# A change to a kernel

A Trainium2 kernel in raw Bass. Each change is traced through the code before it is run; then its result is given, and at the end why.

## The inputs

From the reference program:

~~~python
kernel_name = 'mk_xattn_ffn_d2_seqx_r8_4e3fd6'
~~~

The reference program's inputs, by name, type and shape:

~~~text
x: float32 [4, 512, 128]
ctx_1024: float32 [4, 77, 128]
L0_xattn_Wq: float32 [128, 128]
L0_xattn_bq: float32 [128]
L0_xattn_Wk: float32 [128, 128]
L0_xattn_bk: float32 [128]
L0_xattn_Wv: float32 [128, 128]
L0_xattn_bv: float32 [128]
L0_xattn_Wo: float32 [128, 128]
L0_xattn_bo: float32 [128]
L0_ffn_W1: float32 [512, 128]
L0_ffn_b1: float32 [512]
L0_ffn_W2: float32 [128, 512]
L0_ffn_b2: float32 [128]
L1_xattn_Wq: float32 [128, 128]
L1_xattn_bq: float32 [128]
L1_xattn_Wk: float32 [128, 128]
L1_xattn_bk: float32 [128]
L1_xattn_Wv: float32 [128, 128]
L1_xattn_bv: float32 [128]
L1_ffn_w_gate: int32 [384, 128]
L1_ffn_w_up: int32 [384, 128]
L1_ffn_w_down: int32 [128, 384]
~~~

## The kernel

This version passes the check below. Parts that the changes do not touch are left out, as marked.

~~~python
from contextlib import ExitStack
import numpy as np
import concourse.bass as bass
from concourse import mybir
F32 = mybir.dt.float32
F32R = mybir.dt.float32r
BF16 = mybir.dt.bfloat16
I32 = mybir.dt.int32
ALU = mybir.AluOpType
ACT = mybir.ActivationFunctionType
AX = mybir.AxisListType
P = 128
B, S, D = 4, 512, 128
TILES = S // P
KV = 77
H, HD = 16, 8
KP = 80
G = 4
HG = H // G
GK = HG * KP
CH = H * KP // P
HALF = CH // 2
V_CHUNKS = (range(0, 3), range(3, HALF))
GROUP_FROM = {0: 0, 2: 1, HALF: 2, HALF + 2: 3}
WARM = 15
ACT_TILES = 2
QSLOTS = 3
KC = 2 * GK + P
VW = 2 * HG * (HD + 1)
F0 = 512 // P
F1 = 384 // P
EPS = 1e-5
NEG = -1e30
QSCALE = 1.0 / 127.0
FIRST = {"ident": P, "wq0x3": G * 96, "bq0x3": G, "wq0": P, "bq0": 1}
EARLY = {"wk0": G * 96, "bk0": G, "headmask": HG, "ctxp": B * 240}
LATE = {"wv0": P, "bv0": 1, "wo0": P, "w1": 512, "w2": 512, "b1": F0, "wk1": P, "wq1": P, "wv1": P,
        "bk1": 1, "bq1": 1, "vmask": CH * 8}
MASKS = {"ident16": P, "masks": GK, "maskt": CH * 78}
ROWS = {"bo0": P, "b2": P, "bv1": P}
INTS = {"gate": 384, "up": 384, "down": 384}
def columns(widths):
    at, out = 0, {}
    for name, w in widths.items():
        out[name] = slice(at, at + w)
        at += w
    return out, at
class Ring:
    def __init__(self, banks, full, freed, keys):
        self.banks, self.full, self.freed = banks, full, freed
        self.at = {k: n for n, k in enumerate(keys)}
        assert len(self.at) == len(keys)
    def bank(self, key):
        return self.banks[self.at[key] % len(self.banks)]
    def full_sem(self, key):
        return self.full[self.at[key] % len(self.banks)]
    def freed_sem(self, key):
        return self.freed[self.at[key] % len(self.banks)]
    def claim(self, eng, key):
        n = self.at[key] // len(self.banks)
        if n:
            eng.wait_ge(self.freed_sem(key), n)
    def wait_full(self, eng, key):
        eng.wait_ge(self.full_sem(key), self.at[key] // len(self.banks) + 1)
    def wait_taken(self, eng, key):
        eng.wait_ge(self.freed_sem(key), self.at[key] // len(self.banks) + 1)
def tensor_steps():
    u = [("s", 0, t, g) for t, g in s_units()]
    s = [("xT", 0, 0), ("k0",), ("q0",)] + u[:3] + [("xT", 0, 1)] + u[3:7] + [("q", 1)] + u[7:]
    s += [("xT", 0, 2), ("m", 0)]
    s += mix(0)
    s += mix(1)
    s += mix(2)
    s += mix(3)
    a = av_units(3)
    s += [("oT", 2)] + a[:2] + [("y", 0, 2)] + a[2:5] + [("xT", 1, 0)] + a[5:]
    s += [("h", 0), ("oT", 3), ("xT", 1, 1), ("y", 1, 0), ("h", 1), ("y", 0, 3), ("xT", 1, 2), ("y", 1, 1),
          ("h", 2), ("xT", 2, 0), ("xT", 1, 3), ("sim", 0), ("y", 1, 2), ("xT", 2, 1), ("h", 3), ("pT", 0),
          ("sim", 1), ("y", 1, 3), ("y", 2, 0), ("xT", 2, 2), ("pT", 1), ("sim", 2), ("y", 2, 1), ("xT", 2, 3),
          ("pT", 2), ("sim", 3), ("y", 2, 2), ("xT", 3, 0), ("xT", 3, 1), ("gu", 0), ("pT", 3), ("y", 2, 3),
          ("gu", 1), ("y", 3, 0), ("xT", 3, 2), ("gu", 2), ("xT", 3, 3), ("y", 3, 1), ("gu", 3), ("y", 3, 2),
          ("y", 3, 3)]
    return s
def norm_order():
    return [(0, b) for b in range(B)] + [(1, 0), (1, 1), (1, 2), (2, 0), (1, 3), (2, 1), (2, 2), (2, 3),
                                         (3, 0), (3, 1), (3, 2), (3, 3)]
def av_units(b):
    return [("av", b, t, u) for t in range(TILES) for u in range(2)]
def mix(b):
    p = [("p", b, c) for c in range(CH)]
    s = [("s", b + 1, t, g) for t, g in s_units()] if b + 1 < B else []
    a = av_units(b - 1) if b else [("v0", vb, u) for vb in range(B) for u in range(2)]
    def some(queue, n):
        out = queue[:n]
        del queue[:n]
        return out
    def only(there, *steps):
        return list(steps) if there else []
    if b == 0:
        out = some(a, 1) + some(p, 2) + some(a, 3) + [("q", 2)]
        for n in (3, 3, 3, 3, 3):
            out += some(s, n) + some(p, 1)
        return out + s + some(a, 1) + some(p, 1) + [("m", 1)] + some(a, 1) + some(p, 1) + a + p
    out = some(p, 2) + only(b >= 2, ("oT", b - 2)) + only(b == 1, ("xT", 0, 3))
    out += some(a, 1) + only(b == 3, ("gamma",)) + some(p, 1) + some(s, 3)
    out += some(a, 1) + only(b == 1, ("q", 3)) + only(b >= 2, ("y", 0, b - 2)) + some(p, 1) + some(s, 3)
    out += some(a, 1) + only(b == 3, ("k1",)) + some(p, 1) + some(s, 3)
    out += some(a, 1) + some(p, 1) + some(s, 3) + some(p, 1) + some(s, 2)
    out += some(a, 1) + some(p, 1) + some(s, 2) + some(a, 1) + some(p, 1)
    out += only(b + 1 < B, ("m", b + 1)) + some(a, 1) + some(p, 1) + a
    out += only(b == 3, ("kq",), ("bq",), ("v1",))
    return out
def s_units():
    return [(t, g) for t in range(TILES) for g in range(G)]
# ... lines 115 to 138 left out
def build(nc, x, first, early, masks, late, rows, ints, selector, out):
# ... lines 140 to 148 left out
    with ExitStack() as ctx:
        def sb(name, shape, dt=F32):
            return ctx.enter_context(nc.sbuf_tensor(name, shape, dt))
        def sem(name):
            return ctx.enter_context(nc.semaphore(name))
        def ring(name, n, keys):
            banks = [ctx.enter_context(nc.psum_tensor(f"{name}{i}", [P, 512], F32)) for i in range(n)]
            return Ring(banks, [sem(f"{name}_full{i}") for i in range(n)], [sem(f"{name}_freed{i}") for i in range(n)], keys)
        tk, sk, ek = ring_keys(steps)
        T = ring("turn", 2, tk)
        SR = ring("score", 3, sk)
        ER = ring("exp", 3, ek)
        fw = sb("first_sb", [P, fn])
        ew = sb("early_sb", [P, en])
        lw = sb("late_sb", [P, ln_])
        rw = sb("rows_sb", [P, rn])
        iw = sb("ints_sb", [P, inn], I32)
        E = {n: fw[:, c] for n, c in fc.items()} | {n: ew[:, c] for n, c in ec.items()}
        L = {n: lw[:, c] for n, c in lc.items()}
        R = {n: rw[:, c] for n, c in rc.items()}
        mw = sb("masks_sb", [P, mn], BF16)
        ident16, masks16, maskt16 = (mw[:, mc[n]] for n in ("ident16", "masks", "maskt"))
        ctxp = E["ctxp"].rearrange("p (b c) -> p b c", b=B)
        ident = E["ident"]
        w1q = sb("w1_ternary", [P, 512], F32R)
        w2q = sb("w2_ternary", [P, 512])
        gu_w = sb("gate_up_w", [P, 768], F32R)
        down_w = sb("down_w", [P, 384])
        ones = sb("ones", [P, P])
        half = sb("minus_half", [P, TILES])
        gsum = sb("abs_sums", [P, 2])
        thr = sb("threshold", [P, 4])
        kst = sb("k0_stack", [P, B, 2, KC], F32R)
        below = sb("below", [P, 512])
        vx = sb("v0_block", [P, B, CH, VW])
        k1 = sb("k1T", [P, B * KV])
        kq = sb("wq_k1", [P, B * KV])
        bqb = sb("bq1_columns", [P, P])
        bqk = sb("bq1_k1", [P, B * KV])
        v1 = sb("v1", [KV, B, D])
        xs = sb("x_sb", [P, B, TILES, D])
        xb = sb("x_bias", [P, B, TILES, D])
        xh = sb("x_hat", [P, B, TILES, D])
        xt = sb("x_hatT", [P, B, S])
        hi = sb("hi", [P, B, S], F32R)
        lo = sb("lo", [P, B, S], F32R)
# ... lines 195 to 203 left out
        pr = sb("probs0", [P, 2, CH, S])
# ... lines 205 to 207 left out
        m1 = sb("max1", [P, B, TILES])
# ... lines 209 to 212 left out
        sg = pr[:, 0, F0:F0 + 3]
        p1T = pr[0:KV, :, F0 + 3]
        sm = pr[:, :, F0 + 4, 0:TILES * KV].rearrange("p s (t k) -> p s t k", t=TILES)
# ... lines 216 to 220 left out
        q_in = [sem(f"q_stack_in{b}") for b in range(B)]
        out_done = sem("out_done")
        ln_stats, ln_mv, ln_ve, ln_rstd, ln_shift, ln_xh, ln_xh_pool = (
            sem(n) for n in ("ln_stats", "ln_mv", "ln_ve", "ln_rstd", "ln_shift", "ln_xhat", "ln_xhat_pool"))
        hi_done = sem("hi_done")
        bias_done = sem("bias_done")
        consts = sem("consts_done")
        kzero = sem("k_stack_zeroed")
        dprep = sem("vector_prep")
        khi_done = sem("k_hi_done")
        kfirst = sem("k_first_batch")
        krest = sem("k_other_batches")
        q0hi_done = sem("q0_hi_done")
        vones = sem("v_ones_done")
        mzero = sem("max_columns_zeroed")
        mrow_part = sem("max_rows_part")
        wq_done = sem("ternary_done")
        i_done = sem("int_weights_done")
        bq_done = sem("bq_columns_done")
        mhi_done, mhl_done = sem("max_hi_done"), sem("max_hi_lo_done")
        rs_done = sem("rsum0_done")
        sim_max, sim_sub, p1_done, s1_done, r1_done = (
            sem(n) for n in ("sim_max", "sim_shifted", "probs1_done", "sum1_done", "rsum1_done"))
        masked_first = sem("masked_first")
        half_done, cast_done = sem("minus_half_done"), sem("cast_done")
        block = ctx.enter_context(nc.Block())
        hi_order = [("q", b) for b in range(1, B)] + [("x", 1, b) for b in range(B)] + [("x", 3, b) for b in range(B)]
        norm_at = {k: n for n, k in enumerate(norm_order())}
        hi_at = {k: n + 1 for n, k in enumerate(hi_order)}
        @block.sync
        def _(sp):
            sp.dma_start(xs[:, 0], x_dram[0]).then_inc(x_in[0], 16)
            sp.dma_start(fw[:], first).then_inc(first_in, 16)
            sp.dma_start(ew[:], early).then_inc(early_in, 16)
            sp.dma_start(xs[:, 1], x_dram[1]).then_inc(x_in[1], 16)
            sp.dma_start(mw[:], masks).then_inc(masks_in, 16)
            sp.dma_start(lw[:], late).then_inc(late_in, 16)
            sp.dma_start(rw[:], rows.partition_broadcast(P)).then_inc(rows_in, 16)
# ... lines 259 to 279 left out
        def _(pe):
            def turn_x(l, b):
                key = ("xT", l, b)
                ring_ = ER if l in (0, 2) else T
                ring_.claim(pe, key)
                if l == 0 and b == 0:
                    pe.wait_ge(first_in, 16)
                pe.wait_ge(ln_xh, norm_at[l, b] + 1)
                pe.wait_ge(ln_xh_pool, norm_at[l, b] + 1)
                for t in range(TILES):
                    last = nc.tensor.transpose(ring_.bank(key)[:, t * P:(t + 1) * P], xh[:, b, t], ident)
                last.then_inc(ring_.full_sem(key), 1)
            def project_q(b):
                ER.claim(pe, ("q", b))
                ER.wait_taken(pe, ("xT", 0, b))
                nc.tensor.matmul(ER.bank(("q", b))[:], E["wq0"], xt[:, b], start=True,
                                 stop=True).then_inc(ER.full_sem(("q", b)), 1)
            def keys0():
                pe.wait_ge(early_in, 16)
                for g in range(G):
                    ER.claim(pe, ("k0", g))
                    nc.tensor.matmul(ER.bank(("k0", g))[0:96, 0:B * KV].rearrange("p (b k) -> p b k", b=B),
                                     E["wk0"][:, g * 96:(g + 1) * 96], ctxp[:, :, 0:KV],
                                     start=True, stop=True).then_inc(ER.full_sem(("k0", g)), 1)
            def queries0():
                ER.wait_taken(pe, ("xT", 0, 0))
                for g in range(G):
                    ER.claim(pe, ("q0", g))
                    nc.tensor.matmul(ER.bank(("q0", g))[0:96, :], E["wq0x3"][:, g * 96:(g + 1) * 96], xt[:, 0],
                                     start=True, stop=True).then_inc(ER.full_sem(("q0", g)), 1)
            def values0(b, u):
                key = ("v0", b, u)
                SR.claim(pe, key)
                if b == 0 and u == 0:
                    pe.wait_ge(late_in, 16)
                for n, c in enumerate(V_CHUNKS[u]):
                    off = (P * c) % KP
                    last = nc.tensor.matmul(SR.bank(key)[:, P * n:P * (n + 1)], ctxp[:, b, off:off + P],
                                            L["wv0"], start=True, stop=True)
                last.then_inc(SR.full_sem(key), 1)
            def gamma():
                SR.claim(pe, ("gamma",))
                pe.wait_ge(consts, 1)
                pe.wait_ge(dprep, 2)
                nc.tensor.matmul(SR.bank(("gamma",))[:, 0:2], ones[:], gsum[:], start=True,
                                 stop=True).then_inc(SR.full_sem(("gamma",)), 1)
            def scores(b, t, g):
                key = ("s", b, t, g)
# ... lines 328 to 341 left out
                nc.tensor.matmul(o, qst[0:96, b % QSLOTS, g, t * P:(t + 1) * P], kst[0:96, b, g // 2, kcol:kcol + GK],
                                 start=True, stop=t > 0).then_inc(*((SR.full_sem(key), 1) if t else (masked_first, 1)))
                if t == 0:
                    nc.tensor.matmul(o, ident16, masks16, start=False, stop=True).then_inc(SR.full_sem(key), 1)
            def scores_t(b, c):
                key = ("p", b, c)
# ... lines 348 to 363 left out
                nc.tensor.matmul(o[:, 0:78], ident16, maskt16[:, 78 * c:78 * c + 78],
                                 start=False, stop=True, skip_group_check=True).then_inc(ER.full_sem(key), 1)
            def turn_max(b):
                key = ("m", b)
                T.claim(pe, key)
                pe.wait_ge(mhl_done, b + 1)
                for t in range(TILES):
                    last = nc.tensor.transpose(T.bank(key)[:, t * P:(t + 1) * P], mhl[:, t], ident)
                last.then_inc(T.full_sem(key), 1)
# ... lines 373 to 391 left out
            def turn_attended(b):
                key = ("oT", b)
                T.claim(pe, key)
                for pair in range(2):
                    T.wait_taken(pe, ("av", b, pair))
                for t in range(TILES):
                    last = nc.tensor.transpose(T.bank(key)[:, t * P:(t + 1) * P], at0[:, b % 2, t], ident)
                last.then_inc(T.full_sem(key), 1)
            def output(l, b, lhs, rhs):
                key = ("y", l, b)
                T.claim(pe, key)
                n = len(rhs)
                for t in range(TILES):
                    for f in range(n):
                        last = nc.tensor.matmul(T.bank(key)[:, t * P:(t + 1) * P], lhs(f, t), rhs[f],
                                                start=f == 0, stop=f == n - 1)
                last.then_inc(T.full_sem(key), 1)
            def hidden0(b):
                T.wait_taken(pe, ("xT", 1, b))
                if b == 0:
                    pe.wait_ge(wq_done, 2)
                for f in range(F0):
                    ring_ = SR if f % 2 else ER
                    key = ("h", b, f)
                    ring_.claim(pe, key)
                    nc.tensor.matmul(ring_.bank(key)[:], w1q[:, f * P:(f + 1) * P], hi[:, b], start=True, stop=False)
                    nc.tensor.matmul(ring_.bank(key)[:], w1q[:, f * P:(f + 1) * P], lo[:, b],
                                     start=False, stop=True).then_inc(ring_.full_sem(key), 1)
            def keys1():
                SR.claim(pe, ("k1",))
                nc.tensor.matmul(SR.bank(("k1",))[:, 0:B * KV].rearrange("p (b k) -> p b k", b=B), L["wk1"],
                                 ctxp[:, :, 0:KV], start=True, stop=True).then_inc(SR.full_sem(("k1",)), 1)
            def project_keys1(key, weights):
                SR.claim(pe, key)
                SR.wait_taken(pe, ("k1",))
                nc.tensor.matmul(SR.bank(key)[:, 0:B * KV], weights, k1[:], start=True, stop=True)\
                    .then_inc(SR.full_sem(key), 1)
            def values1():
                SR.claim(pe, ("v1",))
                for b in range(B):
                    last = nc.tensor.matmul(SR.bank(("v1",))[0:KV, b * D:(b + 1) * D], ctxp[:, b, 0:KV], L["wv1"],
                                            start=True, stop=True)
                last.then_inc(SR.full_sem(("v1",)), 1)
            def sim1(b):
                key = ("sim", b)
                SR.claim(pe, key)
                ER.wait_taken(pe, ("xT", 2, b))
                if b == 0:
                    SR.wait_taken(pe, ("kq",))
                for t in range(TILES):
                    last = nc.tensor.matmul(SR.bank(key)[:, t * KV:(t + 1) * KV], xt[:, b, t * P:(t + 1) * P],
                                            kq[:, b * KV:(b + 1) * KV], start=True, stop=True)
                last.then_inc(SR.full_sem(key), 1)
            def turn_probs1(b):
                key = ("pT", b)
                ER.claim(pe, key)
                pe.wait_ge(p1_done, b + 1)
                for t in range(TILES):
                    last = nc.tensor.transpose(ER.bank(key)[0:KV, t * P:(t + 1) * P], p1[:, b % 2, t], ident)
                last.then_inc(ER.full_sem(key), 1)
            def gate_up(b):
                T.wait_taken(pe, ("xT", 3, b))
                if b == 0:
                    pe.wait_ge(i_done, 3)
                for f in range(F1):
                    for ring_, key, col in ((ER, ("gate", b, f), 0), (SR, ("up", b, f), 384)):
                        ring_.claim(pe, key)
                        w = gu_w[:, col + f * P:col + (f + 1) * P]
                        nc.tensor.matmul(ring_.bank(key)[:], w, hi[:, b], start=True, stop=False)
                        nc.tensor.matmul(ring_.bank(key)[:], w, lo[:, b], start=False, stop=True).then_inc(ring_.full_sem(key), 1)
            pe.wait_ge(consts, 1)
            for _ in range(WARM):
                nc.tensor.matmul(T.banks[0][:, 0:P], ones[:], ones[:], start=True, stop=True)
            for st in steps:
# ... lines 466 to 506 left out
                elif st[:2] == ("y", 0):
                    T.wait_taken(pe, ("oT", b))
                    output(0, b, lambda f, t: at0T[:, b % 2, t * P:(t + 1) * P], [L["wo0"]])
                elif st[:2] == ("y", 1):
# ... lines 511 to 514 left out
                elif st[:2] == ("y", 2):
                    ER.wait_taken(pe, ("pT", b))
                    if b == 0:
                        SR.wait_taken(pe, ("v1",))
# ... lines 519 to 525 left out
        def _(act):
            def x_hat(l, b):
                act.wait_ge(ln_shift, norm_at[l, b] + 1)
                for t in range(ACT_TILES):
                    last = nc.scalar.activation(xh[:, b, t], xs[:, b, t], ACT.Identity, bias=shift[:, b, t:t + 1],
                                                scale=rstd[:, b, t:t + 1])
                last.then_inc(ln_xh, 1)
            def x_hi(l, b):
                T.wait_full(act, ("xT", l, b))
                nc.scalar.activation(hi[:, b], T.bank(("xT", l, b))[:], ACT.Copy).then_inc(hi_done, 1)
            def copy_xT(l, b):
                key = ("xT", l, b)
                ring_ = ER if l in (0, 2) else T
                ring_.wait_full(act, key)
                nc.scalar.activation(xt[:, b], ring_.bank(key)[:], ACT.Copy).then_inc(ring_.freed_sem(key), 1)
            def q_hi(b):
                ER.wait_full(act, ("q", b))
                nc.scalar.activation(hi[:, b], ER.bank(("q", b))[:], ACT.Identity, bias=E["bq0"]).then_inc(hi_done, 1)
            def take_max(b):
                key = ("m", b)
                T.wait_full(act, key)
                for g in range(G):
                    last = nc.scalar.activation(qst[96:P, b % QSLOTS, g], T.bank(key)[96:P, :], ACT.Copy)
                    last.then_inc(*((T.freed_sem(key), 1) if g == G - 1 else (mrow_part, 1)))
            def copy_oT(b):
                key = ("oT", b)
                T.wait_full(act, key)
                nc.scalar.activation(at0T[:, b % 2], T.bank(key)[:], ACT.Identity,
                                     bias=L["bv0"]).then_inc(T.freed_sem(key), 1)
            def keys_hi():
                act.wait_ge(early_in, 16)
                w = B * KV
                for g in range(G):
                    key = ("k0", g)
                    ER.wait_full(act, key)
                    nc.scalar.activation(khi[:, g * w:(g + 1) * w], ER.bank(key)[0:96, 0:w], ACT.Identity,
                                         bias=E["bk0"][0:96, g:g + 1]).then_inc(khi_done, 1)
            def queries0_hi(groups):
                for g in groups:
                    ER.wait_full(act, ("q0", g))
                    nc.scalar.activation(qst[0:96, 0, g], ER.bank(("q0", g))[0:96, :], ACT.Identity,
                                         bias=E["bq0x3"][0:96, g:g + 1]).then_inc(q0hi_done, 1)
            def place_keys(groups, batches, done):
                for g in groups:
                    ER.wait_taken(act, ("k0", g))
                    src = khi[:, g * B * KV:(g + 1) * B * KV].rearrange("p (b k) -> p b k", b=B)
                    for j in range(HG):
                        col = (g % 2) * (GK + P) + j * KP
                        last = nc.scalar.activation(kst[0:96, batches, g // 2, col:col + KV], src[:, batches],
                                                    ACT.Copy, scale=E["headmask"][0:96, j:j + 1])
                last.then_inc(done, 1)
            def exp(b, c):
                key = ("p", b, c)
                ER.wait_full(act, key)
                if b >= 2 and c == 0:
                    T.wait_full(act, ("av", b - 2, 1))
                nc.scalar.activation(pr[:, b % 2, c], ER.bank(key)[:], ACT.Exp,
                                     scale=HD ** -0.5).then_inc(ER.freed_sem(key), 1)
            def relu(b):
                for f in range(0, F0, 2):
                    key = ("h", b, f)
                    ER.wait_full(act, key)
                    if b >= 2 and f == 0:
                        T.wait_full(act, ("y", 1, b - 2))
                    if b == 1 and f == 0:
                        T.wait_full(act, ("av", 3, 1))
                    nc.scalar.activation(hT[:, b % 2, f], ER.bank(key)[:], ACT.Relu,
                                         bias=L["b1"][:, f:f + 1]).then_inc(ER.freed_sem(key), 1)
            def exp1(b):
                act.wait_ge(sim_sub, b + 1)
                if b >= 2:
                    ER.wait_full(act, ("pT", b - 2))
                    act.wait_ge(s1_done, b - 1)
                nc.scalar.activation(p1[:, b % 2], sm[:, b % 2], ACT.Exp, scale=D ** -0.5).then_inc(p1_done, 1)
            def silu(b):
                for f in range(F1):
                    key = ("gate", b, f)
                    ER.wait_full(act, key)
                    n = b * F1 + f
                    if n >= 3:
                        SR.wait_taken(act, ("up", *divmod(n - 3, F1)))
                    nc.scalar.activation(sg[:, n % 3], ER.bank(key)[:], ACT.Silu,
                                         scale=QSCALE).then_inc(ER.freed_sem(key), 1)
            def copy_pT(b):
                key = ("pT", b)
                ER.wait_full(act, key)
                if b >= 2:
                    T.wait_full(act, ("y", 2, b - 2))
                nc.scalar.activation(p1T[:, b % 2], ER.bank(key)[0:KV, :], ACT.Copy).then_inc(ER.freed_sem(key), 1)
            x_hat(0, 0)
            copy_xT(0, 0)
            keys_hi()
            queries0_hi(range(0, 2))
# ... lines 619 to 626 left out
            take_max(0)
            act.wait_ge(late_in, 16)
            for b in range(B):
                for k, *n in mix(b):
                    if k == "p":
                        exp(*n)
                    elif k == "xT":
                        copy_xT(*n)
                    elif k == "q":
                        q_hi(*n)
                    elif k == "m":
                        take_max(*n)
                    elif k == "oT":
                        copy_oT(*n)
                    if k == "p" and n[1] == 7:
                        if b == 0:
                            x_hat(0, 3)
                        elif b >= 2:
                            x_hat(1, b - 2)
            copy_oT(2)
            x_hi(1, 0)
            x_hat(1, 2)
            relu(0)
            copy_oT(3)
            x_hi(1, 1)
            relu(1)
            x_hi(1, 2)
            x_hat(2, 0)
            x_hat(1, 3)
            relu(2)
            copy_xT(2, 0)
            x_hi(1, 3)
            x_hat(2, 1)
            exp1(0)
            copy_xT(2, 1)
            relu(3)
            copy_pT(0)
            x_hat(2, 2)
            exp1(1)
            copy_xT(2, 2)
            copy_pT(1)
            x_hat(2, 3)
            exp1(2)
            copy_xT(2, 3)
            copy_pT(2)
            x_hat(3, 0)
            exp1(3)
            x_hi(3, 0)
            x_hat(3, 1)
            x_hi(3, 1)
            silu(0)
            copy_pT(3)
            x_hat(3, 2)
            silu(1)
            x_hi(3, 2)
            x_hat(3, 3)
            silu(2)
            x_hi(3, 3)
            silu(3)
        @block.gpsimd
        def _(pool):
            nc.gpsimd.memset(ones[:], 1.0).then_inc(consts, 1)
            nc.gpsimd.memset(half[:], -0.5).then_inc(half_done, 1)
            nc.gpsimd.memset(kst[0:96, :, :, GK:GK + P].bitcast(F32), 0.0).then_inc(kzero, 1)
            pads = [kst[0:96, :, :, c:c + GK].bitcast(F32).rearrange("p b u (j k) -> p b u j k", k=KP)[..., KV:KP]
                    for c in (0, GK + P)]
            for b in range(B):
# ... lines 694 to 696 left out
            def rstd_of(l, b):
                n = norm_at[l, b]
                pool.wait_ge(ln_mv, n + 1)
                nc.gpsimd.tensor_scalar(ve[:, b], mv[:, b, :, 1], EPS, None, ALU.add).then_inc(ln_ve, 1)
                nc.gpsimd.tensor_scalar(nmean[:, b], mv[:, b, :, 0], -1.0, None, ALU.mult)
                pool.wait_ge(ln_ve, n + 1)
# ... lines 703 to 709 left out
            def add_bias(l, b):
                if l == 0:
                    pool.wait_ge(x_in[b], 16)
                    pool.wait_ge(rows_in, 16)
                else:
                    T.wait_taken(pool, ("y", l - 1, b))
                bias = R["bo0"] if l == 0 else R["b2"]
                nc.gpsimd.tensor_tensor(xb[:, b], xs[:, b], bias.unsqueeze(1).broadcast_to([P, TILES, D]),
                                        ALU.add).then_inc(bias_done, 1)
            def place_keys(g, batches, done):
                ER.wait_taken(pool, ("k0", g))
                src = khi[:, g * B * KV:(g + 1) * B * KV].rearrange("p (b k) -> p b k", b=B)[:, batches]
                for j in range(HG):
                    col = (g % 2) * (GK + P) + j * KP
                    last = nc.gpsimd.tensor_scalar(kst[0:96, batches, g // 2, col:col + KV], src.bitcast(F32),
                                                   E["headmask"][0:96, j:j + 1], None, ALU.mult)
                last.then_inc(done, 1)
            pool.wait_ge(half_done, 1)
            rstd_of(0, 0)
            pool.dma_start(kst[96:P].rearrange("p b u c -> p b (u c)"),
                           selector.unsqueeze(1).broadcast_to([2 * H, B, 2 * KC])).then_inc(sel_in, 16)
            nc.gpsimd.memset(mhl[:, :, 0:96], 0.0).then_inc(mzero, 1)
            rstd_of(0, 1)
# ... lines 733 to 743 left out
            pool.wait_ge(consts, 2)
            nc.gpsimd.tensor_scalar(bqb[:], bqb[:], L["bq1"], None, ALU.add).then_inc(bq_done, 1)
            for b in range(B):
                add_bias(0, b)
# ... lines 748 to 756 left out
        def _(dve):
            def ln_begin(l, b):
                n = norm_at[l, b]
                if l == 0:
                    dve.wait_ge(x_in[b], 16)
                else:
                    T.wait_taken(dve, ("y", l - 1, b))
                for t in range(TILES):
                    last = nc.vector.bn_stats(stats[:, b, t], xs[:, b, t])
                last.then_inc(ln_stats, 1)
                dve.wait_ge(ln_stats, n + 1)
                for t in range(TILES):
                    last = nc.vector.bn_aggr(mv[:, b, t], stats[:, b, t])
                last.then_inc(ln_mv, 1)
            def q_lo(b):
                dve.wait_ge(hi_done, hi_at["q", b])
                nc.vector.scalar_tensor_tensor(lo[:, b], ER.bank(("q", b))[:], E["bq0"], hi[:, b].bitcast(F32),
                                               ALU.add, ALU.subtract).then_inc(ER.freed_sem(("q", b)), 1)
            def x_lo(l, b):
                dve.wait_ge(hi_done, hi_at["x", l, b])
                nc.vector.tensor_tensor(lo[:, b], T.bank(("xT", l, b))[:], hi[:, b].bitcast(F32),
                                        ALU.subtract).then_inc(T.freed_sem(("xT", l, b)), 1)
            def keys_lo():
                dve.wait_ge(early_in, 16)
                w = B * KV
                for g in range(G):
                    dve.wait_ge(khi_done, g + 1)
                    mid = khi[32:64, g * w:(g + 1) * w]
                    nc.vector.scalar_tensor_tensor(mid, ER.bank(("k0", g))[32:64, 0:w], E["bk0"][32:64, g:g + 1],
                                                   mid.bitcast(F32), ALU.add,
                                                   ALU.subtract).then_inc(ER.freed_sem(("k0", g)), 1)
            def place_keys(g):
                ER.wait_taken(dve, ("k0", g))
                src = khi[:, g * B * KV:g * B * KV + KV]
                for j in range(HG):
                    col = (g % 2) * (GK + P) + j * KP
                    last = nc.vector.tensor_scalar(kst[0:96, 0, g // 2, col:col + KV], src.bitcast(F32),
                                                   E["headmask"][0:96, j:j + 1], None, ALU.mult)
                if g:
                    last.then_inc(kfirst, 1)
            def queries0_lo(g):
                dve.wait_ge(q0hi_done, g + 1)
                low = qst[64:96, 0, g]
                nc.vector.scalar_tensor_tensor(low, ER.bank(("q0", g))[64:96, :], E["bq0x3"][64:96, g:g + 1],
                                               low.bitcast(F32), ALU.add,
                                               ALU.subtract).then_inc(ER.freed_sem(("q0", g)), 1)
            def values0(b, u):
                key = ("v0", b, u)
# ... lines 805 to 809 left out
                for half_ in range(2):
                    c0 = half_ * HALF + cs[0]
                    vm = L["vmask"].rearrange("p (c h) -> p c h", h=8)[:, c0:c0 + len(cs)]
                    last = nc.vector.tensor_tensor(
                        vx[:, b, c0:c0 + len(cs)].rearrange("p c (h e) -> p c h e", e=HD + 1)[:, :, :, 0:HD],
                        v[:, :, 8 * half_:8 * half_ + 8], vm.unsqueeze(3).broadcast_to([P, len(cs), 8, HD]), ALU.mult)
                last.then_inc(SR.freed_sem(key), 1)
            def abs_sums():
                dve.wait_ge(late_in, 16)
                for i, name in enumerate(("w1", "w2")):
                    nc.vector.tensor_reduce(gsum[:, i:i + 1], L[name], AX.X, ALU.add,
                                            apply_absolute_value=True).then_inc(dprep, 1)
            def ternary():
                SR.wait_full(dve, ("gamma",))
# ... lines 824 to 826 left out
                nc.vector.tensor_scalar(thr[:, 2:4], g[:, 0:2], -0.5 / n, -0.5 * EPS, ALU.mult,
                                        ALU.add).then_inc(SR.freed_sem(("gamma",)), 1)
                SR.wait_taken(dve, ("gamma",))
                for i, (name, dst) in enumerate((("w1", w1q), ("w2", w2q))):
# ... lines 831 to 834 left out
                    nc.vector.scalar_tensor_tensor(dst[:], L[name], thr[:, i:i + 1], below[:], ALU.is_gt,
                                                   ALU.subtract).then_inc(wq_done, 1)
            def maxima(b, t, g):
                key = ("s", b, t, g)
                SR.wait_full(dve, key)
                s_ = SR.bank(key)[:, 0:GK].rearrange("p (h k) -> p h k", h=HG)
                nc.vector.tensor_reduce(mx[:, b, t, HG * g:HG * g + HG], s_[:, :, 0:KV], AX.X,
                                        ALU.max).then_inc(SR.freed_sem(key), 1)
            def max_parts(b):
                for u in s_units()[-3:]:
                    SR.wait_taken(dve, ("s", b, *u))
                if b:
                    T.wait_full(dve, ("m", b - 1))
                else:
                    dve.wait_ge(mzero, 1)
                nc.vector.tensor_copy(mhl[:, :, 96:96 + H].bitcast(F32R), mx[:, b]).then_inc(mhi_done, 1)
                dve.wait_ge(mhi_done, b + 1)
                nc.vector.tensor_tensor(mhl[:, :, 96 + H:P], mx[:, b], mhl[:, :, 96:96 + H],
                                        ALU.subtract).then_inc(mhl_done, 1)
            def normalise(b, pair):
                key = ("av", b, pair)
                T.wait_full(dve, key)
                v = T.bank(key)[:, 0:4 * VW].rearrange("p (h e) -> p h e", e=HD + 1)
                nc.vector.reciprocal(rs[:, b, pair], v[:, :, HD]).then_inc(rs_done, 1)
                dve.wait_ge(rs_done, 2 * b + pair + 1)
                if b >= 2:
                    T.wait_full(dve, ("oT", b - 2))
                nc.vector.tensor_tensor(at0[:, b % 2, 2 * pair:2 * pair + 2].rearrange("p t (h e) -> p (t h) e", e=HD),
                                        v[:, :, 0:HD], rs[:, b, pair].unsqueeze(2).broadcast_to([P, 32, HD]),
                                        ALU.mult).then_inc(T.freed_sem(key), 1)
            def residual(l, b):
                key = ("y", l, b)
                T.wait_full(dve, key)
                src = xs
                if l < 2:
                    dve.wait_ge(bias_done, B * l + b + 1)
                    src = xb
                y = T.bank(key)[:].rearrange("p (t d) -> p t d", t=TILES)
                if l == 2:
                    dve.wait_ge(r1_done, b + 1)
                    for t in range(TILES):
                        last = nc.vector.scalar_tensor_tensor(xs[:, b, t], y[:, t], r1[:, b, t:t + 1], xs[:, b, t],
                                                              ALU.mult, ALU.add)
                else:
                    last = nc.vector.tensor_tensor(xs[:, b], y, src[:, b], ALU.add)
                last.then_inc(T.freed_sem(key), 1)
            def relu(b):
                for f in range(1, F0, 2):
                    key = ("h", b, f)
                    SR.wait_full(dve, key)
                    if b >= 2 and f == 1:
                        T.wait_full(dve, ("y", 1, b - 2))
                    nc.vector.tensor_scalar(hT[:, b % 2, f], SR.bank(key)[:], L["b1"][:, f:f + 1], 0.0, ALU.add,
                                            ALU.max).then_inc(SR.freed_sem(key), 1)
            def keys1():
                SR.wait_full(dve, ("k1",))
                nc.vector.tensor_scalar(k1[:], SR.bank(("k1",))[:, 0:B * KV], L["bk1"], None, ALU.add)\
                    .then_inc(SR.freed_sem(("k1",)), 1)
            def copy_keys1(key, dst):
                SR.wait_full(dve, key)
                nc.vector.tensor_copy(dst[:], SR.bank(key)[:, 0:B * KV]).then_inc(SR.freed_sem(key), 1)
            def values1():
                dve.wait_ge(rows_in, 16)
                SR.wait_full(dve, ("v1",))
                nc.vector.tensor_tensor(v1[:], SR.bank(("v1",))[0:KV, :].rearrange("p (b d) -> p b d", b=B),
                                        R["bv1"][0:KV].unsqueeze(1).broadcast_to([KV, B, D]),
                                        ALU.add).then_inc(SR.freed_sem(("v1",)), 1)
            def softmax1(b):
                key = ("sim", b)
                SR.wait_full(dve, key)
                if b == 0:
                    SR.wait_taken(dve, ("bq",))
                if b >= 2:
                    dve.wait_ge(p1_done, b - 1)
                s_ = sm[:, b % 2]
                nc.vector.tensor_tensor(s_, SR.bank(key)[:, 0:TILES * KV].rearrange("p (t k) -> p t k", t=TILES),
                                        bqk[:, b * KV:(b + 1) * KV].unsqueeze(1).broadcast_to([P, TILES, KV]),
                                        ALU.add).then_inc(SR.freed_sem(key), 1)
                SR.wait_taken(dve, key)
                nc.vector.tensor_reduce(m1[:, b], s_, AX.X, ALU.max).then_inc(sim_max, 1)
                dve.wait_ge(sim_max, b + 1)
                nc.vector.tensor_tensor(s_, s_, m1[:, b].unsqueeze(2).broadcast_to([P, TILES, KV]),
                                        ALU.subtract).then_inc(sim_sub, 1)
            def sums1(b):
                dve.wait_ge(p1_done, b + 1)
                nc.vector.tensor_reduce(s1[:, b], p1[:, b % 2], AX.X, ALU.add).then_inc(s1_done, 1)
                dve.wait_ge(s1_done, b + 1)
                nc.vector.reciprocal(r1[:, b], s1[:, b]).then_inc(r1_done, 1)
            def gated(b):
                for f in range(F1):
                    key = ("up", b, f)
                    SR.wait_full(dve, key)
                    ER.wait_taken(dve, ("gate", b, f))
                    if b >= 2 and f == 0:
                        T.wait_full(dve, ("y", 3, b - 2))
                    nc.vector.scalar_tensor_tensor(hT[:, b % 2, f], SR.bank(key)[:], QSCALE * QSCALE,
                                                   sg[:, (b * F1 + f) % 3], ALU.mult, ALU.mult)\
                        .then_inc(SR.freed_sem(key), 1)
            ln_begin(0, 0)
            ln_begin(0, 1)
            keys_lo()
            place_keys(0)
# ... lines 937 to 948 left out
            for b in range(B):
                if b == 3:
                    abs_sums()
                for k, *n in mix(b):
# ... lines 953 to 964 left out
                    elif k == "k1":
                        keys1()
                    elif k == "kq":
                        copy_keys1(("kq",), kq)
                    elif k == "bq":
                        copy_keys1(("bq",), bqk)
                    elif k == "v1":
                        values1()
                    elif k == "y":
                        residual(*n)
                        ln_begin(1, n[1])
            residual(0, 2)
            ln_begin(1, 2)
            normalise(3, 0)
            x_lo(1, 0)
            normalise(3, 1)
            relu(0)
            x_lo(1, 1)
            residual(1, 0)
            ln_begin(2, 0)
            relu(1)
            residual(0, 3)
            x_lo(1, 2)
            ln_begin(1, 3)
            residual(1, 1)
            ln_begin(2, 1)
            relu(2)
            x_lo(1, 3)
            softmax1(0)
            residual(1, 2)
            ln_begin(2, 2)
            sums1(0)
            relu(3)
            softmax1(1)
            residual(1, 3)
            ln_begin(2, 3)
            residual(2, 0)
            ln_begin(3, 0)
            sums1(1)
            softmax1(2)
            residual(2, 1)
            ln_begin(3, 1)
            softmax1(3)
            sums1(2)
            residual(2, 2)
            ln_begin(3, 2)
            x_lo(3, 0)
            x_lo(3, 1)
            gated(0)
            sums1(3)
            residual(2, 3)
            ln_begin(3, 3)
            gated(1)
            residual(3, 0)
            x_lo(3, 2)
            x_lo(3, 3)
            gated(2)
            residual(3, 1)
            gated(3)
            residual(3, 2)
            residual(3, 3)
def kernel(**inputs):
    import concourse.bacc as bacc
    from concourse.bass_utils import run_bass_kernel_spmd
    a = {k: np.asarray(v) for k, v in inputs.items()}
    def pack(widths, parts, dtype=np.float32):
        cols, n = columns(widths)
        out = np.zeros((P, n), dtype)
        for name, c in cols.items():
            v = parts[name]
            out[:v.shape[0], c] = v.reshape(v.shape[0], -1)
        return out
    ctxp = np.zeros((P, B, 3, KP), np.float32)
    ctxp[:, :, :, :KV] = a["ctx_1024"].transpose(2, 0, 1)[:, :, None, :]
    def three_times(v):
        return np.concatenate([np.tile(v[..., 32 * g:32 * g + 32], 3) for g in range(G)], -1)
# ... lines 1041 to 1045 left out
    key, head = hk % KP, hk // KP
# ... lines 1047 to 1049 left out
    kcol = np.tile(np.arange(KP), HG)
# ... lines 1051 to 1076 left out
    args = [nc.dram_tensor(f"in_{n}", v.shape, mybir.dt.from_np(v.dtype), kind="ExternalInput").ap()
            for n, v in arrays.items()]
    out = nc.dram_tensor("out", (B * S, D), F32, kind="ExternalOutput").ap()
# ... lines 1080 to 1083 left out
~~~

## The check

Each version is built for the chip and then run in the instruction-level simulator with its race detector on. The run must end, and the outputs must be finite and agree with the reference within bounds. A version can fail by a data race, a semaphore race, a deadlock, NaN or inf, wrong values, a read of memory that it has not written, or a refusal by the build. The simulator fills memory that was never written with NaN and refuses most reads of bytes that still belong to an earlier tile. The race detector takes semaphore waits and drains, with what follows from them, as order. Queue order serves between TensorE's matmuls and transposes, except in the row-tile case below; on another engine it does not order a compute instruction's write after an earlier compute instruction's read, whatever the distance. It also counts as data races, when nothing orders them, two engines on one PSUM bank and 32-partition quadrant, reads included; two matmuls from different row tiles of one tiling mode into one bank and quadrant; and two Pool instructions in which different Q7 cores both read or both write the same 16 partitions, the cores being counted from each operand's start partition. A wait on an engine's compute instruction covers its earlier compute instructions. Most reads of SBUF or PSUM bytes last written under another tensor's name are refused, padding included.

## Change 1, to the kernel above

~~~diff
--- before.py
+++ after.py
@@ -23,7 +23,7 @@
 V_CHUNKS = (range(0, 3), range(3, HALF))
 GROUP_FROM = {0: 0, 2: 1, HALF: 2, HALF + 2: 3}
 WARM = 15
-ACT_TILES = 2
+ACT_TILES = 3
 QSLOTS = 3
 KC = 2 * GK + P
 VW = 2 * HG * (HD + 1)
@@ -74,15 +74,15 @@
     s += mix(3)
     a = av_units(3)
     s += [("oT", 2)] + a[:2] + [("y", 0, 2)] + a[2:5] + [("xT", 1, 0)] + a[5:]
-    s += [("h", 0), ("oT", 3), ("xT", 1, 1), ("y", 1, 0), ("h", 1), ("y", 0, 3), ("xT", 1, 2), ("y", 1, 1),
-          ("h", 2), ("xT", 2, 0), ("xT", 1, 3), ("sim", 0), ("y", 1, 2), ("xT", 2, 1), ("h", 3), ("pT", 0),
-          ("sim", 1), ("y", 1, 3), ("y", 2, 0), ("xT", 2, 2), ("pT", 1), ("sim", 2), ("y", 2, 1), ("xT", 2, 3),
-          ("pT", 2), ("sim", 3), ("y", 2, 2), ("xT", 3, 0), ("xT", 3, 1), ("gu", 0), ("pT", 3), ("y", 2, 3),
-          ("gu", 1), ("y", 3, 0), ("xT", 3, 2), ("gu", 2), ("xT", 3, 3), ("y", 3, 1), ("gu", 3), ("y", 3, 2),
+    s += [("h", 0), ("oT", 3), ("xT", 1, 1), ("y", 0, 3), ("y", 1, 0), ("xT", 1, 2), ("h", 1), ("xT", 1, 3),
+          ("h", 2), ("y", 1, 1), ("xT", 2, 0), ("sim", 0), ("h", 3), ("y", 1, 2), ("xT", 2, 1), ("pT", 0),
+          ("y", 1, 3), ("sim", 1), ("y", 2, 0), ("xT", 2, 2), ("sim", 2), ("pT", 1), ("xT", 2, 3), ("y", 2, 1),
+          ("sim", 3), ("pT", 2), ("y", 2, 2), ("xT", 3, 0), ("pT", 3), ("gu", 0), ("xT", 3, 1), ("y", 2, 3),
+          ("gu", 1), ("xT", 3, 2), ("y", 3, 0), ("gu", 2), ("xT", 3, 3), ("y", 3, 1), ("gu", 3), ("y", 3, 2),
           ("y", 3, 3)]
     return s
 def norm_order():
-    return [(0, b) for b in range(B)] + [(1, 0), (1, 1), (1, 2), (2, 0), (1, 3), (2, 1), (2, 2), (2, 3),
+    return [(0, b) for b in range(B)] + [(1, 0), (1, 1), (1, 2), (1, 3), (2, 0), (2, 1), (2, 2), (2, 3),
                                          (3, 0), (3, 1), (3, 2), (3, 3)]
 def av_units(b):
     return [("av", b, t, u) for t in range(TILES) for u in range(2)]
@@ -239,8 +239,8 @@
         bq_done = sem("bq_columns_done")
         mhi_done, mhl_done = sem("max_hi_done"), sem("max_hi_lo_done")
         rs_done = sem("rsum0_done")
-        sim_max, sim_sub, p1_done, s1_done, r1_done = (
-            sem(n) for n in ("sim_max", "sim_shifted", "probs1_done", "sum1_done", "rsum1_done"))
+        sim_max, p1_done, s1_done, r1_done = (
+            sem(n) for n in ("sim_max", "probs1_done", "sum1_done", "rsum1_done"))
         masked_first = sem("masked_first")
         half_done, cast_done = sem("minus_half_done"), sem("cast_done")
         block = ctx.enter_context(nc.Block())
@@ -435,12 +435,15 @@
             def sim1(b):
                 key = ("sim", b)
                 SR.claim(pe, key)
+                if b == 0:
+                    SR.wait_taken(pe, ("bq",))
+                o = SR.bank(key)[:, 0:TILES * KV].rearrange("p (t k) -> p t k", t=TILES)
+                bq_row = bqk[0:1, b * KV:(b + 1) * KV].unsqueeze(1).broadcast_to([1, TILES, KV])
+                nc.tensor.matmul(o, ones[0:1, :], bq_row, start=True, stop=True)
                 ER.wait_taken(pe, ("xT", 2, b))
-                if b == 0:
-                    SR.wait_taken(pe, ("kq",))
                 for t in range(TILES):
-                    last = nc.tensor.matmul(SR.bank(key)[:, t * KV:(t + 1) * KV], xt[:, b, t * P:(t + 1) * P],
-                                            kq[:, b * KV:(b + 1) * KV], start=True, stop=True)
+                    last = nc.tensor.matmul(o[:, t], xt[:, b, t * P:(t + 1) * P], kq[:, b * KV:(b + 1) * KV],
+                                            start=False, stop=True, skip_group_check=True)
                 last.then_inc(SR.full_sem(key), 1)
             def turn_probs1(b):
                 key = ("pT", b)
@@ -592,11 +595,13 @@
                     nc.scalar.activation(hT[:, b % 2, f], ER.bank(key)[:], ACT.Relu,
                                          bias=L["b1"][:, f:f + 1]).then_inc(ER.freed_sem(key), 1)
             def exp1(b):
-                act.wait_ge(sim_sub, b + 1)
+                SR.wait_taken(act, ("sim", b))
                 if b >= 2:
                     ER.wait_full(act, ("pT", b - 2))
                     act.wait_ge(s1_done, b - 1)
                 nc.scalar.activation(p1[:, b % 2], sm[:, b % 2], ACT.Exp, scale=D ** -0.5).then_inc(p1_done, 1)
+            def silu_table():
+                nc.scalar.activation(sg[0:1, 0, 0:1], ones[0:1, 0:1], ACT.Silu)
             def silu(b):
                 for f in range(F1):
                     key = ("gate", b, f)
@@ -649,33 +654,34 @@
             relu(0)
             copy_oT(3)
             x_hi(1, 1)
+            x_hat(1, 3)
+            x_hi(1, 2)
             relu(1)
-            x_hi(1, 2)
+            x_hi(1, 3)
+            relu(2)
             x_hat(2, 0)
-            x_hat(1, 3)
-            relu(2)
             copy_xT(2, 0)
-            x_hi(1, 3)
             x_hat(2, 1)
             exp1(0)
+            relu(3)
             copy_xT(2, 1)
-            relu(3)
             copy_pT(0)
             x_hat(2, 2)
+            copy_xT(2, 2)
             exp1(1)
-            copy_xT(2, 2)
+            x_hat(2, 3)
             copy_pT(1)
-            x_hat(2, 3)
+            copy_xT(2, 3)
             exp1(2)
-            copy_xT(2, 3)
             copy_pT(2)
             x_hat(3, 0)
             exp1(3)
             x_hi(3, 0)
+            copy_pT(3)
+            silu_table()
             x_hat(3, 1)
+            silu(0)
             x_hi(3, 1)
-            silu(0)
-            copy_pT(3)
             x_hat(3, 2)
             silu(1)
             x_hi(3, 2)
@@ -902,19 +908,13 @@
             def softmax1(b):
                 key = ("sim", b)
                 SR.wait_full(dve, key)
-                if b == 0:
-                    SR.wait_taken(dve, ("bq",))
+                o = SR.bank(key)[:, 0:TILES * KV].rearrange("p (t k) -> p t k", t=TILES)
+                nc.vector.tensor_reduce(m1[:, b], o, AX.X, ALU.max).then_inc(sim_max, 1)
+                dve.wait_ge(sim_max, b + 1)
                 if b >= 2:
                     dve.wait_ge(p1_done, b - 1)
-                s_ = sm[:, b % 2]
-                nc.vector.tensor_tensor(s_, SR.bank(key)[:, 0:TILES * KV].rearrange("p (t k) -> p t k", t=TILES),
-                                        bqk[:, b * KV:(b + 1) * KV].unsqueeze(1).broadcast_to([P, TILES, KV]),
-                                        ALU.add).then_inc(SR.freed_sem(key), 1)
-                SR.wait_taken(dve, key)
-                nc.vector.tensor_reduce(m1[:, b], s_, AX.X, ALU.max).then_inc(sim_max, 1)
-                dve.wait_ge(sim_max, b + 1)
-                nc.vector.tensor_tensor(s_, s_, m1[:, b].unsqueeze(2).broadcast_to([P, TILES, KV]),
-                                        ALU.subtract).then_inc(sim_sub, 1)
+                nc.vector.tensor_tensor(sm[:, b % 2], o, m1[:, b].unsqueeze(2).broadcast_to([P, TILES, KV]),
+                                        ALU.subtract).then_inc(SR.freed_sem(key), 1)
             def sums1(b):
                 dve.wait_ge(p1_done, b + 1)
                 nc.vector.tensor_reduce(s1[:, b], p1[:, b % 2], AX.X, ALU.add).then_inc(s1_done, 1)
@@ -980,43 +980,43 @@
             normalise(3, 1)
             relu(0)
             x_lo(1, 1)
+            residual(0, 3)
+            ln_begin(1, 3)
             residual(1, 0)
             ln_begin(2, 0)
+            x_lo(1, 2)
             relu(1)
-            residual(0, 3)
-            x_lo(1, 2)
-            ln_begin(1, 3)
+            x_lo(1, 3)
+            relu(2)
             residual(1, 1)
             ln_begin(2, 1)
-            relu(2)
-            x_lo(1, 3)
             softmax1(0)
+            sums1(0)
+            relu(3)
             residual(1, 2)
             ln_begin(2, 2)
-            sums1(0)
-            relu(3)
-            softmax1(1)
             residual(1, 3)
             ln_begin(2, 3)
+            softmax1(1)
+            sums1(1)
             residual(2, 0)
             ln_begin(3, 0)
-            sums1(1)
             softmax1(2)
             residual(2, 1)
+            softmax1(3)
             ln_begin(3, 1)
-            softmax1(3)
+            x_lo(3, 0)
             sums1(2)
             residual(2, 2)
             ln_begin(3, 2)
-            x_lo(3, 0)
             x_lo(3, 1)
+            sums1(3)
             gated(0)
-            sums1(3)
             residual(2, 3)
             ln_begin(3, 3)
+            x_lo(3, 2)
             gated(1)
             residual(3, 0)
-            x_lo(3, 2)
             x_lo(3, 3)
             gated(2)
             residual(3, 1)
~~~

### Trace

1. The hunks in order.
   - `ACT_TILES` goes from 2 to 3, which affects `xh` tile ownership.
   - The TensorE tail order changes, and with it the T, SR and ER keys. In `norm_order`, (1,3) now precedes (2,0).
   - `sim_sub` is removed.
   - `sim1` adds a K=1 matmul of `ones[0:1]` and `bqk[0:1]` into the SR bank, then accumulates onto it.
   - `exp1` waits on the SR freed semaphore.
   - `silu_table` is new. It reads `ones[0:1, 0:1]` and writes `sg[0:1, 0, 0:1]`.
   - The ACT tail is reordered.
   - `softmax1` reduces from PSUM and writes `sm` once.
   - The DVE tail is reordered.

2. `ACT_TILES`: does every tile still get written? ACT loops over 0..2. Pool's share is in `rstd_of`, whose end is left out, so the split cannot be confirmed there. `ln_xh` and `ln_xh_pool` still have one target each per norm. The write of `xh` after the old transposes follows `ln_shift`, `ln_mv` and `T.wait_taken(dve, ("y", l - 1, b))`, which lie behind those transposes.

3. Norm order.
   - ACT `x_hat` now runs (1,2), (1,3), (2,0), (2,1), (2,2), (2,3), (3,0), (3,1), (3,2), (3,3).
   - DVE `ln_begin` has (1,3), (2,0), (2,1) and so on. Both match the list.
   - Pool's tail loop is left out.
   - `x_hi` stays in `hi_order`.

4. `sim1` operands.
   - `bqb` is broadcast along its columns by `L["bq1"]`, so each row of `bqk` is the same sum over bq1 and k1. Row 0 suffices.
   - K=1, M=128 and N=4*77=308 fit one bank.
   - Who writes `bqk`? DVE's `copy_keys1(("bq",), bqk)`. `SR.wait_taken(pe, ("bq",))` covers it, and also the earlier `kq` copy on DVE.
   - `ones` was waited for by `pe.wait_ge(consts, 1)`.
   - The first matmul's `start=True` clears the bank's bits and sets columns 0..307. The four matmuls with `start=False` then add, as the Trainium skill's PSUM page states, so the values are right.
   - A K=1 matmul at partition 0 and K=128 matmuls are not two row tiles of one tiling mode.

5. `softmax1` and `exp1`.
   - The reduce increments `sim_max`, and `dve.wait_ge(sim_max, b + 1)` precedes the use of `m1`.
   - For b=2 the write of `sm[:, 0]` follows `p1_done >= 1`, so `exp1(0)` has read it. For b=3 the wait is 2.
   - `SR.freed_sem(key)` is incremented only by the subtract, so `exp1` sees finished `sm`.
   - The subtract reads one PSUM input and one SBUF input, which is legal.
   - `exp1(2)` needs `s1_done` 1 and `exp1(3)` needs 2. `sums1(0)` and `sums1(1)` come earlier on DVE.

6. Deadlock, first trips of the tail.
   - T keys run oT2, av30, y02, av31, xT10, oT3, xT11, y03, y10, xT12, xT13, y11, y12, y13, y20, y21, y22, xT30, xT31, y23, xT32, y30, xT33, y31, y32, y33.
   - y03 needs oT3 freed, which is `copy_oT(3)` after `relu(0)`. h0 is issued before.
   - xT12 needs y03 freed, which is `residual(0, 3)`, now before `residual(1, 0)`.
   - xT13 needs `x_hat(1, 3)`, which ACT issues before `x_hi(1, 2)`. `ln_begin(1, 3)` is earlier on DVE.
   - ACT `relu(1)` needs h1, issued before xT13. No cycle.

7. Deadlock, middle.
   - `softmax1(0)` needs sim0, which needs `copy_xT(2, 0)`, which needs `x_hat(2, 0)` and `ln_begin(2, 0)`. All are earlier in their queues.
   - `sums1(0)` needs `exp1(0)`, which precedes ACT `relu(3)`.
   - `sums1(1)` needs `exp1(1)` behind `copy_xT(2, 2)`. xT22 stands after y20, whose bank needs only y12 freed by `residual(1, 2)`, which is earlier.
   - sim1 needs the bank of sim0, sim2 that of h31, and sim3 that of h33. All are freed.
   - `softmax1(3)` follows `residual(2, 1)`, and y21 precedes sim3 on TensorE. It closes.

8. Deadlock, end.
   - `x_lo(3, 0)` needs `x_hi(3, 0)` after `exp1(3)`, which needs `softmax1(3)`, earlier on DVE.
   - gu0 claims gate banks of xT23, pT2 and pT3, and up banks of sim1, sim2 and sim3, so it completes without `gated(0)`.
   - xT31 claims the bank of y22, freed by `residual(2, 2)`. `x_hi(3, 1)` follows `silu(0)`, then `x_lo(3, 1)`.
   - gu1 needs the up banks that `gated(0)` frees before `x_lo(3, 2)`.
   - gu2 needs `gated(1)`, which is before `x_lo(3, 3)`.
   - No cycle shows.

9. `silu_table`: `ones` is a Pool memset ordered through `consts`, TensorE and the ring waits. `sg` is `pr[:, 0, 4:7]`. Its batch-2 readers are older than many `T.wait_full` waits on ACT. Those directions close. The write carries no increment.

10. Is the write of `sg[0:1, 0, 0:1]` ordered with the next write there?
   - `silu(0)` at f=0 has n=0, so it writes `sg[:, 0]`, which includes partition 0, column 0.
   - Between them ACT executes `act.wait_ge(ln_shift, norm_at[3, 1] + 1)` in `x_hat(3, 1)`, then `ER.wait_full(act, ("gate", 0, 0))`. The `n >= 3` wait is skipped.
   - The first rests on Pool and DVE work for (3,1), behind y(2,1), and nothing there waits on ACT after `copy_pT(3)`.
   - For the second, TensorE passed `p1_done` 4, `xT(3, 0)` taken, `i_done`, and the ER claim of the bank of xT(2,3). Each depends on ACT instructions older than `silu_table`.
   - An increment behind it, `ln_xh` of `x_hat(3, 1)`, would cover it, but TensorE waits for that only in `xT(3, 1)`, now placed after `("gu", 0)`.
   - No chain from the dummy write to the real write exists. The order is queue order alone.

11. Does queue order serve here? The detector takes semaphore waits and drains as order, and names queue order as serving between TensorE instructions. For ACT it expressly denies a write after a read, but does not spell out write after write. The Trainium skill's PSUM page calls ScalarE's queue strict FIFO, which concerns issue. It does not say that two writes complete in order. This pair is therefore an unordered overlap by the stated terms, with some doubt. The value itself would hardly suffer.

12. Weighing. Rings, accumulation bits and buffer reuse close, and no hang or wrong value follows. The remaining fault is the unsignalled ACT write to `sg[0:1, 0, 0:1]`, followed by `silu(0)`'s write of the same element. It is present on every schedule if same-engine writes count. The forecast is a data race, with passing the main alternative.

Verdict before the run: it fails with a data race (chance of passing: 46 in 100).

### Result

The version failed with a data race.

~~~text
RaceCondition: Single-core race (core 0)
WRITE(probs0) without proper synchronization with prior op WRITE(probs0) which is Activation instruction #152, but this WRITE is only synchronized with Activation instructions through #150.
Prior Instruction I-1496 : ACT Activation out=[dt.float32@probs0_set+2048:[[10240, 1], [1, 1]]] in=[dt.float32@ones_set:[[128, 1], [1, 1]], 0, 1, 0] func=ActivationFunctionType.Silu 
Current Instruction I-1502 : ACT Activation wait:S[exp_full2]>=24 out=[dt.float32@probs0_set+2048:[[10240, 128], [1, 512]]] in=[dt.float32@exp2_set:[[512, 128], [1, 512]], 0, 0.007874015748031496, 0] func=ActivationFunctionType.Silu  update:S[exp_freed2]++1
~~~

## Trying a fix

Step 10 found this fault. Prior I-1496 is `silu_table`'s write of one `probs0` element; current I-1502 is `silu(0)` overwriting it. Its wait `exp_full2` >= 24 synchronizes Activation only through #150, short of #152. A completion increment and an explicit wait are missing.

~~~diff
--- before.py
+++ after.py
@@ -243,4 +243,5 @@
             sem(n) for n in ("sim_max", "probs1_done", "sum1_done", "rsum1_done"))
         masked_first = sem("masked_first")
+        table_done = sem("silu_table_done")
         half_done, cast_done = sem("minus_half_done"), sem("cast_done")
         block = ctx.enter_context(nc.Block())
@@ -602,5 +603,5 @@
                 nc.scalar.activation(p1[:, b % 2], sm[:, b % 2], ACT.Exp, scale=D ** -0.5).then_inc(p1_done, 1)
             def silu_table():
-                nc.scalar.activation(sg[0:1, 0, 0:1], ones[0:1, 0:1], ACT.Silu)
+                nc.scalar.activation(sg[0:1, 0, 0:1], ones[0:1, 0:1], ACT.Silu).then_inc(table_done, 1)
             def silu(b):
                 for f in range(F1):
@@ -608,4 +609,6 @@
                     ER.wait_full(act, key)
                     n = b * F1 + f
+                    if n == 0:
+                        act.wait_ge(table_done, 1)
                     if n >= 3:
                         SR.wait_taken(act, ("up", *divmod(n - 3, F1)))
~~~

The dummy activation now signals completion, and `silu(0)` waits for that count before its first write of `sg[:, 0]`. The increment comes from an earlier ACT instruction, so the wait adds no cycle, and nothing else raises the semaphore. `sim_sub` was removed, so the semaphore total returns to its former value. The remaining risk is a later race or wrong value in the reordered tail, which this message may have hidden; the traced rings close, so passing is likely. Chance of passing: 87 in 100.

The patched version passed the check.

The run confirms that an increment on the dummy activation and a wait before `silu(0)`'s first write close the race, and no second fault showed; the patched version was not run on a chip. The patch cures the fault: the wait states the one missing order. All of the change stays, early dummy included. It gives up only the freedom to issue `silu(0)`'s first activation before the dummy completes. No other printed place needs it.

## Why change 1 failed

The deciding rule comes from the check: it takes semaphore waits and drains as order, and queue order is named as serving only between TensorE instructions. Before the change, `silu(0)` made the first write of `sg[:, 0]` in the tail, so no such pair existed. The Trainium skill's PSUM page calls ScalarE's queue strict FIFO, and three `x_hat(3, 1)` activations stand between the writes, so harm on a chip is unlikely but not settled (not run).

The trace in hindsight. Step 10 decided it and holds: it followed each wait between the two writes to ACT work older than the dummy. Step 11 left open whether queue order serves for two ACT writes; the result settles that it does not for the checker. Step 1 is false on one point, without effect on the verdict: the SR keys do not change, because both tails issue the SR users in the same order (h 0, h 1, h 2, sim 0, h 3, sim 1 to sim 3, then the up halves); only the T and ER orders change. Step 2 rested on the left-out end of `rstd_of`, step 3 on Pool's unprinted tail, and the T order of the `av` keys in step 6 on `ring_keys`; the patched version keeps all of these and passes. The trace named no second fault, and the run showed none.

To carry over. When a dummy activation is added only to bring in a function early, check whether its output overlaps a buffer that is used elsewhere, and whether a wait before the next read or write of those bytes, on the same engine too, depends on the completion of the dummy or of a later compute instruction of its engine, or, on the same engine, an explicit drain stands between the two. Between compute instructions the check takes queue order instead only on TensorE, except for two matmuls from different row tiles of one tiling mode into one bank and quadrant.
